# A change to a kernel

A Trainium2 kernel in raw Bass for eight cores. Each change is traced through the code before it is run; then its result is given, and at the end why.

## The inputs

From the reference program:

~~~python
kernel_name = 'mk_prb_d1_jaxref_1024_3d6b6d'
def setup_inputs(seed: int = 0):
    np.random.seed(seed)
    _w = jnp.asarray
    def _L0_attn_setup():
        import jax, jax.numpy as jnp
        import numpy as np
        D_K = 128
        key = jax.random.key(seed)
        ks = jax.random.split(key, 5)
        B, T, D = (4, 2048, 1024)
        scale = 0.02
        return {'x': jax.random.normal(ks[0], (B, T, D), dtype=jnp.float32), 'Wq': jax.random.normal(ks[1], (D, D_K), dtype=jnp.float32) * scale, 'Wk': jax.random.normal(ks[2], (D, D_K), dtype=jnp.float32) * scale, 'Wv': jax.random.normal(ks[3], (D, D_K), dtype=jnp.float32) * scale, 'Wo': jax.random.normal(ks[4], (D_K, D), dtype=jnp.float32) * scale}
    _L0_attn_in = _L0_attn_setup()
    def _L0_ffn_setup():
        import jax, jax.numpy as jnp
        import numpy as np
        B, S, D_MODEL, D_FF = (4, 2048, 1024, 4096)
        def _quantum_transform(hidden, theta, w_real, w_imag):
            imag = w_imag * jnp.sin(theta + hidden * 0.1)
            quantum_phase = jnp.cos(theta) * w_real + jnp.sin(theta) * w_imag
            return hidden + quantum_phase * imag * 0.1
        key = jax.random.key(seed)
        ks = jax.random.split(key, 8)
        return {'x': jax.random.normal(ks[0], (B, S, D_MODEL), dtype=jnp.float32), 'W1': jax.random.normal(ks[1], (D_MODEL, D_FF), dtype=jnp.float32) * (1.0 / np.sqrt(D_MODEL)), 'b1': jnp.zeros((D_FF,), dtype=jnp.float32), 'quantum_phases': jax.random.normal(ks[2], (D_FF,), dtype=jnp.float32) * (2.0 * np.pi), 'quantum_weights_real': jax.random.normal(ks[3], (D_FF,), dtype=jnp.float32) * 0.1, 'quantum_weights_imag': jax.random.normal(ks[4], (D_FF,), dtype=jnp.float32) * 0.1, 'W2': jax.random.normal(ks[5], (D_FF, D_MODEL), dtype=jnp.float32) * (1.0 / np.sqrt(D_FF)), 'b2': jnp.zeros((D_MODEL,), dtype=jnp.float32)}
    _L0_ffn_in = _L0_ffn_setup()
    _d = {
        "L0_attn_x": _L0_attn_in["x"],
        "L0_attn_Wq": _L0_attn_in["Wq"],
        "L0_attn_Wk": _L0_attn_in["Wk"],
        "L0_attn_Wv": _L0_attn_in["Wv"],
        "L0_attn_Wo": _L0_attn_in["Wo"],
        "L0_ffn_W1": _L0_ffn_in["W1"],
        "L0_ffn_b1": _L0_ffn_in["b1"],
        "L0_ffn_quantum_phases": _L0_ffn_in["quantum_phases"],
        "L0_ffn_quantum_weights_real": _L0_ffn_in["quantum_weights_real"],
        "L0_ffn_quantum_weights_imag": _L0_ffn_in["quantum_weights_imag"],
        "L0_ffn_W2": _L0_ffn_in["W2"],
        "L0_ffn_b2": _L0_ffn_in["b2"],
    }
    _x0 = _d["L0_attn_x"]
    _d["L0_attn_x"] = jax.random.normal(jax.random.fold_in(jax.random.key(seed), 1), (16, 2048, 1024), dtype=_x0.dtype)
    del _x0
    return _d
~~~

## The kernel

This version passes the check below. Parts that the changes do not touch are left out, as marked.

~~~python
import math
import numpy as np
import ml_dtypes
from contextlib import ExitStack
import concourse.bass as bass
import concourse.mybir as mybir
from concourse.bass_utils import run_bass_kernel_spmd
F32 = mybir.dt.float32
BF16 = mybir.dt.bfloat16
AF = mybir.ActivationFunctionType
ALU = mybir.AluOpType
AX = mybir.AxisListType
NCORE = 8
T = 2048
D = 1024
DK = 128
DFF = 4096
NSEQ = 2
NTOK = NSEQ * T
NCD = D // 128
NCF = DFF // 128
GT = 256
NG = NTOK // GT
GPS = T // GT
QSCALE = float(DK) ** -0.5
LNEPS = 1e-5
LAG = 5
NRB = 12
XBAR = 4
WARM = 140
VMASK = 6
RELU_ACT = 16
HEAD = 4
NWIDE = 8
PIECES = (1,) * 20 + (2,) * 6
G0 = 4
NSUP = (NG - G0) // 2
HALF = NCF // 2
S0 = G0 * NCF
NW = S0 + NSUP * NCF
SEND = S0 + 2 * NCF * NSUP
NRING = 5
STAGED_AT = 55
KEPT_AT = 104
PLAIN_AT = 86
NPIECE = len(PIECES)
FIRST = [sum(PIECES[:p]) for p in range(NPIECE)]
PIECE_OF = [p for p in range(NPIECE) for _ in range(PIECES[p])]
MAGIC = 1.5 * 2.0 ** 23
PI_HI = 3.140625
PI_LO = math.pi - PI_HI
UNITS = [(0, c) for c in range(HEAD)]
# ... lines 53 to 57 left out
NU = len(UNITS)
UNIT_OF = {gc: u for u, gc in enumerate(UNITS)}
LAST_UNIT = {g: UNIT_OF[g, NCF - 1] if g < G0 else S0 + NCF * ((g - G0) // 2 + 1) - 1
             for g in range(NG)}
PASSES = [(g, a, b) for a, b in ((0, 6), (6, 12), (12, 18), (18, 25), (25, 32))
          for g in range(2)]
PASSES += [(g, 0, NCF) for g in range(2, G0)]
TURNS = [(UNIT_OF[g, c], c == a, c == b - 1, b == NCF)
         for g, a, b in PASSES for c in range(a, b)]
QK_AT = {20: 0, 28: 1, 37: 2}
QK_AT.update({32 * (g - 1) + 3: g for g in range(XBAR - 1, NG)})
VV_AT = {slot + (1 if g < XBAR else 8): g for slot, g in QK_AT.items()}
LOGITS_AT, PROBS_T_AT, MOVE_AT, EXP_AT, PV_AT = {}, {}, {}, {}, {}
LOAD_AT, STATS_AT, NORM_AT, TRANS_AT, RES_LOAD_AT, B2_AT, WO_AT = {}, {}, {}, {}, {}, {}, {}
LAGS = {}
def n_keys(J):
    return (J % 16 + 1) * 128
def n_seg(J):
    return (J % 16) // 4 + 1
def seg_w(J, si):
    return min(n_keys(J) - si * 512, 512)
def usual_lag(slot):
    return 9 if slot < 62 else LAG
# ... lines 81 to 136 left out
TURNS_AT = second_turns()
PASS_START = [sum(b - a for _, a, b in PASSES[:p]) for p in range(11)]
WO_AFTER = {PASS_START[6] + 2: 0, PASS_START[7] + 2: 1}
# ... lines 140 to 154 left out
TURN_DONE, BANK_DONE, EVICTED = count_turns()
TURN_CALL = {n: ns[-1] for slot in TURNS_AT for ns in TURNS_AT[slot] for n in ns}
PASS_OF_TURN = [p for p, (g, a, b) in enumerate(PASSES) for _ in range(a, b)]
PASS_LAST = [sum(b - a for _, a, b in PASSES[:p + 1]) - 1 for p in range(len(PASSES))]
def ring_of_acts():
    free, buf, given = [(i, None) for i in range(NRB)], {}, {}
    for slot in range(NU + 4):
        done = {HEAD - 1: range(0, HEAD - 1)}.get(slot, range(slot - 1, slot))
        for u in done:
            if 0 <= u < NU and slot >= HEAD - 1:
                buf[u], given[u] = free.pop(0)
        for ns in TURNS_AT.get(slot, []):
            for n in ns:
                free.append((buf[TURNS[n][0]], ns[-1]))
    return buf, given
RB_OF, RB_GIVEN = ring_of_acts()
def on_act(u):
    return (4 <= u < RELU_ACT and u % 2 == 0) or u >= STAGED_AT + 1
ACT_RELUS = [u for u in range(NW) if on_act(u)]
DVE_RELUS = [u for u in range(NU) if not on_act(u)]
RELU_NO = {u: i + 1 for us in (ACT_RELUS, DVE_RELUS) for i, u in enumerate(us)}
# ... lines 176 to 193 left out
LN_BUF, RES_BUF = tiles_in_memory()
RES_X = {t: t for t in range(4)}
RES_X.update({t: RES_BUF[t][0] for t in RES_BUF})
def numbered(keys):
    return {key: i + 1 for i, key in enumerate(keys)}
LOGITS_NO = numbered(LOGITS_AT[s] for s in sorted(LOGITS_AT))
PROBS_T_NO = numbered(key for s in sorted(PROBS_T_AT) for key in PROBS_T_AT[s])
# ... lines 201 to 215 left out
LN_LAND, RES_LAND = count_loads()
def count_stores():
    n, at = [0] * 5, {}
    for tile in range(2 * G0):
        n[RES_X[tile]] += 1
        at[tile] = n[RES_X[tile]]
    return at, n
STORE_NO, STORES = count_stores()
# ... lines 224 to 226 left out
    def attention(slot):
        if slot in QK_AT:
            uses.append(("qk", QK_AT[slot]))
        if slot in VV_AT:
            uses.append(("vv", VV_AT[slot]))
        if slot in LOGITS_AT:
            uses.append(("logits",) + LOGITS_AT[slot])
        for key in PROBS_T_AT.get(slot, []):
            uses.append(("probs_t",) + key)
        if slot in PV_AT:
            uses.append(("pv", PV_AT[slot]))
# ... lines 238 to 245 left out
    before = {key: uses[n - 2] if n >= 2 else None for n, key in enumerate(uses)}
    return bank, before
A_BANK, A_BEFORE = banks_of_attention()
CHAINS = (3, 6, 4, 2, 5, 7, 1)
PIPE = {(s, m): (7 * s + j) % 2 for s in range(NSUP) for j, m in enumerate(CHAINS)}
OUT_OF = {3: ((0, 1, 1), (1, 1, 1)), 6: ((1, 1, 1),), 4: ((1, 0, 1), (0, 0, 1)),
          2: ((1, 0, 1), (1, 1, -1)), 5: ((0, 1, 1), (0, 0, -1)), 7: ((0, 0, 1),),
          1: ((1, 1, 1), (0, 0, 1))}
LAST_OF = {m: "o" if m in (6, 2, 5, 7) else HALF - 1 for m in CHAINS}
SUM_OF = {6: ("21", "11", -1), 2: ("21", "22", 1), 5: ("11", "12", 1), 7: ("12", "22", -1),
          1: ("11", "22", 1)}
LHS_OF = {3: "11", 4: "22", 6: "z6", 2: "21", 5: "z5", 7: "12", 1: "11"}
# ... lines 258 to 272 left out
def start_of(s, c):
    return S0 + 2 * (NCF * s + c)
def ready(s, m, c):
    if c == "o":
        return start_of(s, 0) + (45 if m in (6, 2) else 13)
    if m == 3:
        return start_of(s, c) + 6
    if m == 4:
        return start_of(s, HALF + c) + 6
    return start_of(s, (0 if m == 6 else HALF) + c // 2 * 2 + 1) + 8
LAST_OUT = {(1, 0): 2, (0, 1): 5, (1, 1): 1, (0, 0): 1}
def items_in_time():
# ... lines 285 to 288 left out
    def may_go(s, m, c, tiles):
        j = 7 * s + CHAINS.index(m)
        return ready(s, m, c) <= slot and (c != 0 or empty.get(j - 2, 0) <= slot)
    def chain_ends(s, m, tiles):
        to = slot
# ... lines 294 to 316 left out
ITEM_LIST = [(slot, item) for slot in sorted(ITEMS_AT) for item in ITEMS_AT[slot]]
ITEM_NO, ITEM_SLOT = {}, {}
for _n, (_slot, _item) in enumerate(ITEM_LIST):
    ITEM_NO[_item[:3]], ITEM_SLOT[_item[:3]] = _n + 1, _slot
TILE_NO = {item[:3] + (t,): (n + 1, slot) for n, (slot, item) in enumerate(ITEM_LIST)
           for t in item[3]}
FIRST_SLOT = {}
for _slot, _item in ITEM_LIST:
    FIRST_SLOT.setdefault(_item[:3], _slot)
LAST_SLOT = max(ITEMS_AT) + 8
SUMS_AT = {}
# ... lines 328 to 332 left out
SUM_NO = numbered(key for slot in sorted(SUMS_AT) for key in SUMS_AT[slot])
PLAIN_OUTS = len(EVICTED)
OUT_NO = {key: PLAIN_OUTS + n for key, n in
          numbered(key for slot in sorted(OUTS_AT) for key in OUTS_AT[slot]).items()}
OUTS_OF = {(s, t, r, h): sorted((k for k in OUT_NO if k[0] == s and k[2:5] == (t, r, h)),
                                key=OUT_NO.get)
           for s in range(NSUP) for t in range(2) for r in range(2) for h in range(2)}
QUARTERS = [(t, r, h) for r, h in ((0, 1), (1, 1), (1, 0), (0, 0)) for t in range(2)]
# ... lines 341 to 344 left out
LATE = (1,)
# ... lines 346 to 361 left out
RING_PLACE, RING_AT = blocks_of_weights()
TAIL_AT = {}
# ... lines 364 to 367 left out
BUILDS_AT = {}
# ... lines 369 to 373 left out
BUILD_NO = numbered(key for slot in sorted(BUILDS_AT) for key in BUILDS_AT[slot])
NBUILD = len(BUILD_NO)
NSTAGE = 5
STAGE_OF = [n % NSTAGE if n < 25 else (0, 1, 2, 4)[(n - 25) % 4] for n in range(2 * HALF)]
STAGE_USES = [STAGE_OF.count(i) for i in range(NSTAGE)]
STAGE_TURN = [STAGE_OF[:n].count(STAGE_OF[n]) for n in range(2 * HALF)]
# ... lines 380 to 413 left out
XN_COL = NCF * D
RB_AT = XN_COL + 3 * NCD * GT
STACK = RB_AT + NRB * GT + 512
GRANULE, GIVEN, MOST = granules()
R_X = (2, 5, 1, 4)
R_BEFORE = (5, None, 6, 7)
def build_nc():
    nc = bass.Bass("TRN2", target_bir_lowering=False)
    def dram(name, shape, dt=F32, kind="ExternalInput"):
        return nc.dram_tensor(name, shape, dt, kind=kind).ap()
# ... lines 424 to 434 left out
    with ExitStack() as ctx:
        def sbuf(name, shape, dt=F32):
            return ctx.enter_context(nc.sbuf_tensor(name, shape, dt))
        def psum(name, shape, dt=F32):
            return ctx.enter_context(nc.psum_tensor(name, shape, dt))
        def sem(name):
            return ctx.enter_context(nc.semaphore(name))
        W1_sb = sbuf("W1_sb", [128, NCD * DFF], BF16)
        stack = sbuf("stack", [128, STACK], BF16)
        W2_sb = stack[:, 0:NCF * D]
        Wqkv_sb = sbuf("Wqkv_sb", [128, 3 * NCD * DK], BF16)
        Wq_sb, Wk_sb, Wv_sb = (Wqkv_sb[:, i * NCD * DK:(i + 1) * NCD * DK]
# ... lines 447 to 454 left out
        X = [sbuf(f"X{i}", [128, D])[:] for i in range(5)]
# ... lines 456 to 461 left out
        Q_fm = sbuf("Q_fm", [128, GT], BF16)
        K_fm = sbuf("K_fm", [128, T], BF16)
        V_tm = sbuf("V_tm", [128, T], BF16)
        lg = sbuf("lg", [128, T])
        pr = sbuf("pr", [128, T], BF16)
        pT = sbuf("pT", [128, T], BF16)
        diag = sbuf("diag", [128, 128], BF16)
        o_fm = [sbuf(f"o_fm{i}", [128, GT], BF16)[:] for i in range(3)]
        rb = [stack[:, RB_AT + i * GT:RB_AT + (i + 1) * GT] for i in range(NRB)]
        ss2 = sbuf("ss2", [128, 2 * GT], BF16)
        ss = [ss2[:, i * GT:(i + 1) * GT] for i in range(2)]
        u22 = sbuf("u22", [128, 2 * GT])
        u2 = [u22[:, i * GT:(i + 1) * GT] for i in range(2)]
        ss_wide = [ss2[:], stack[:, SS_COL:SS_COL + 2 * GT]]
        u2_wide = [u22[:], stack[:, U2_COL:U2_COL + 4 * GT].bitcast(F32)]
        b2_sb = stack[:, B2_COL:B2_COL + 2 * D].bitcast(F32)
        WoS_sb = stack[:, WOS_COL:WOS_COL + 512]
        bn = [sbuf(f"bn{i}", [128, 12]) for i in range(2)]
        mv4 = sbuf("mv4", [128, 4])
        rs4 = sbuf("rs4", [128, 4])
        mv = [mv4[:, 2 * i:2 * i + 2] for i in range(2)]
        rs = [rs4[:, 2 * i:2 * i + 2] for i in range(2)]
        mx = sbuf("mx", [128, 8])
        sm4 = sbuf("sm4", [128, 4])
        sm = [sm4[:, 2 * i:2 * i + 2] for i in range(2)]
        psO = [psum(f"psO{i}", [128, 512]) for i in range(4)]
        psW = [psum(f"psW{i}", [128, 512]) for i in range(2)]
        psA = [psum(f"psA{i}", [128, 512]) for i in range(2)]
        s_ones = sem("s_ones")
        s_angle = sem("s_angle")
        s_trig = sem("s_trig")
        s_phase = sem("s_phase")
        s_first = sem("s_first")
        s_second = sem("s_second")
        s_tr = sem("s_tr")
        s_qk = sem("s_qk")
        s_vv = sem("s_vv")
        s_logits = sem("s_logits")
        s_prt = sem("s_prt")
        s_pv = sem("s_pv")
        s_wo = sem("s_wo")
        s_sin = sem("s_sin")
        s_relu_act = sem("s_relu_act")
        s_relu_dve = sem("s_relu_dve")
        s_k = sem("s_k")
        s_v = sem("s_v")
        s_exp = sem("s_exp")
        s_pt = sem("s_pt")
        s_o = sem("s_o")
        s_xn_act = sem("s_xn_act")
        s_xn_dve = sem("s_xn_dve")
        s_u = sem("s_u")
        s_stats = sem("s_stats")
        s_eps = sem("s_eps")
        s_pow = sem("s_pow")
        s_norm = sem("s_norm")
        s_seen = sem("s_seen")
        s_own = sem("s_own")
        s_max = sem("s_max")
        s_sum = sem("s_sum")
        s_diag = sem("s_diag")
        s_evict = sem("s_evict")
        s_item = sem("s_item")
        s_zsum = sem("s_zsum")
        s_build = sem("s_build")
        s_wos = sem("s_wos")
        l_stage = [sem(f"l_stage{i}") for i in range(NSTAGE)]
        l_kept = [sem(f"l_kept{q}") for q in range(4)]
        l_plain = [sem(f"l_plain{i}") for i in range(2)]
        l_ring = [sem(f"l_ring{i}") for i in range(NRING)]
        l_tail = {m: sem(f"l_tail{m}") for m in LATE}
        l_rx = [[sem(f"l_rx{r}{h}") for h in range(2)] for r in range(2)]
        l_b2sb = sem("l_b2sb")
        s_b2 = sem("s_b2")
        l_ro = [[sem(f"l_ro{r}{h}") for h in range(2)] for r in range(2)]
        l_const = sem("l_const")
        l_idn = sem("l_idn")
        l_mask = sem("l_mask")
        l_wqkv = sem("l_wqkv")
        l_wo = sem("l_wo")
        l_xt = sem("l_xt")
        l_pt = sem("l_pt")
        l_b2 = [sem(f"l_b2_{i}") for i in range(5)]
        l_w1 = [sem(f"l_w1_{i}") for i in range(NPIECE)]
        l_w2 = [sem(f"l_w2_{i}") for i in range(NPIECE)]
        l_x = [sem(f"l_x{i}") for i in range(5)]
        l_h = [sem(f"l_h{i}") for i in range(4)]
        l_o = [[sem(f"l_o{i}{h}") for h in range(2)] for i in range(5)]
        b1c = fp_sb[:, 0:NCF]
        thc = fp_sb[:, NCF:2 * NCF]
        wrc = fp_sb[:, 2 * NCF:3 * NCF]
        wic = fp_sb[:, 3 * NCF:4 * NCF]
        tmp = [lg[:, i * NCF:(i + 1) * NCF] for i in range(6)]
        first_bank = psW + psO + psA
        first_sines = [ss[0], ss[1]] + [
            lg[:, 256 + 128 * i:384 + 128 * i].bitcast(BF16) for i in range(NWIDE - 2)]
        def bank_of_unit(u):
            return first_bank[u] if u < NWIDE else psW[u % 2]
        def sines_of_unit(u):
            return first_sines[u] if u < NWIDE else ss[u % 2]
        def unit_before(u):
            return u - NWIDE if u < NWIDE + 2 else u - 2
        def w1_block(c, k):
            p = PIECE_OF[c]
            at = FIRST[p] * D + (k * PIECES[p] + c - FIRST[p]) * 128
            return W1_sb[:, at:at + 128]
        def tokens_of(g):
            if g < G0:
                return xn[g % 3]
            return (xn[1], xn[2], xn_e, xn[0])[(g - G0) % 4]
        def o_of(g):
            if g < G0:
                return o_fm[g % 2]
            return o_fm[2] if g % 2 else o_fm[(g - G0) // 2 % 2]
        def granule(s, key, b):
            at = GRANULE[s, key, b]
            return stack[:, at:at + 512]
        def granule_given(e, s, key, b):
            kind, what = GIVEN[s, key, b]
            if kind == "kept":
                e.wait_ge(l_kept[what // 4], 16 * 4)
            elif kind == "turn":
                left_w2(e, what)
            elif kind == "item":
                e.wait_ge(s_item, ITEM_NO[what])
            else:
                e.wait_ge(s_zsum, SUM_NO[what])
        def left_w2(e, c):
            e.wait_ge(s_second, TURN_DONE[TURN_CALL[NU - NCF + c]])
            e.wait_ge(s_build, NBUILD)
            e.wait_ge(l_plain[0], 16 * 4)
            e.wait_ge(l_plain[1], 16 * 4)
        def staged(n, count=1):
            i, at = STAGE_OF[n // 2], n % 2 * 512
            if i < 2:
                pair = lg[:, 1024 + 512 * i:1536 + 512 * i].bitcast(BF16)
            else:
                pair = (pT, K_fm, V_tm)[i - 2][:, 1024:2048]
            return pair[:, at:at + 512 * count]
        def stages_left(e, *places):
            for i in places:
                e.wait_ge(l_stage[i], 16 * STAGE_USES[i])
        def ws_block(m, q):
            at = (CHAINS.index(m) * 4 + q) * 128
            return ws[at:at + 128, :]
        def weights_of(s, m, c):
            if s == NSUP - 1 and m in LATE:
                at = LATE.index(m) * 8 * D + c * 512
                return W1_sb[:, at:at + 512]
            at = RING_COL + RING_PLACE[s, m, c // 4][0] * 2048 + c % 4 * 512
            return stack[:, at:at + 512]
        def tile_at(s, t, r):
            return 2 * (G0 + 2 * s + r) + t
        def xn_columns(tile):
            g, tt = divmod(tile, 2)
            return tokens_of(g).rearrange("p (k n) -> p k n", k=NCD)[
                :, :, tt * 128:(tt + 1) * 128]
        def normed(tile):
            return {1: pr[:, 0:D], 2: pr[:, D:2 * D],
                    3: lg[:, 1024:1536].bitcast(BF16)}.get(tile, xn_tm[:])
        def bank_emptied(key):
            kind = key[0]
            if kind == "tr":
                return (s_xn_act, key[1] + 1) if key[1] < 3 else (s_xn_dve, key[1] - 2)
            if kind == "unit":
                return s_u, key[1] + 1
            if kind == "qk":
                return s_k, key[1] + 1
            if kind == "vv":
                return s_v, key[1] + 1
            if kind == "logits":
                return s_seen, LOGITS_NO[key[1:]]
            if kind == "probs_t":
                return s_pt, PROBS_T_NO[key[1:]]
            return s_o, key[1] + 1
        def tensor(e):
            def idle_work(n):
                for _ in range(n):
                    e.matmul(psO[3][:, 0:128], diag[:], diag[:], start=True, stop=True,
                             skip_group_check=True)
            def take_bank(*key):
                if A_BEFORE[key] is not None:
                    e.wait_ge(*bank_emptied(A_BEFORE[key]))
                return psA[A_BANK[key]]
            def transpose_tokens(tile):
                e.wait_ge(s_norm, tile + 1)
                if tile == 0:
                    e.wait_ge(l_idn, 16)
                ps = take_bank("tr", tile)[:].bitcast(BF16)
                tm = normed(tile)
                for k in range(NCD):
                    mm = e.transpose(ps[:, k * 128:(k + 1) * 128],
                                     tm[:, k * 128:(k + 1) * 128], idn_sb[:])
                mm.then_inc(s_tr, 1)
            def wait_tokens(g):
                if g == 0:
                    e.wait_ge(s_xn_act, 2)
                elif g == 1:
                    e.wait_ge(s_xn_act, 3)
                    e.wait_ge(s_xn_dve, 1)
                elif g < XBAR:
                    e.wait_ge(s_xn_dve, 2 * g - 1)
                else:
                    e.wait_ge(l_xt, 16 * (2 * (g - XBAR) + 2))
            def first_wide(w):
                s, c = divmod(w - S0, NCF)
                if c == 0:
                    wait_tokens(G0 + 2 * s + 1)
                e.wait_ge(s_u, w - 1)
                for k in range(NCD):
                    mm = e.matmul(
                        psW[w % 2][:], w1_block(c, k), xs[s % 2][:, :, k, :],
                        start=(k == 0), stop=(k == NCD - 1), skip_group_check=True)
                mm.then_inc(s_first, 1)
            def product(s, m, c, tiles):
                if c == "o":
                    g = G0 + 2 * s + (m in (6, 2))
                    e.wait_ge(s_o, 2 * g + 2)
                    if m in (6, 7):
                        e.wait_ge(s_wos, 1)
                    lhs = o_of(g)
                    rhs = {6: WoS_sb, 7: WoS_sb, 2: Wo_sb[:, 0:512], 5: Wo_sb[:, 512:D]}[m]
                else:
                    if m == 3:
                        e.wait_ge(s_relu_act, RELU_NO[S0 + NCF * s + c])
                    elif m == 4:
                        e.wait_ge(s_relu_act, RELU_NO[S0 + NCF * s + HALF + c])
                    elif c % 2 == 0:
                        e.wait_ge(s_zsum, SUM_NO[s, m, c // 2])
                    if s == NSUP - 1 and m in LATE:
                        if c == 0:
                            e.wait_ge(l_tail[m], 16 * 4)
                    elif c % 4 == 0:
                        i, turn = RING_PLACE[s, m, c // 4]
                        e.wait_ge(l_ring[i], 16 * turn)
                    at = c % 2 * 256
                    lhs = granule(s, LHS_OF[m], c // 2)[:, at:at + 256]
                    rhs = weights_of(s, m, c)
                for t in tiles:
                    if c == 0:
                        bank_left(s, m, t)
# ... lines 703 to 705 left out
            def bank_left(s, m, t):
                j = 7 * s + CHAINS.index(m) - 2
                if j < 0:
                    e.wait_ge(s_evict, EVICTED[NU - 1, 2 * PIPE[s, m] + t])
                else:
                    last = CHAINS[j % 7]
                    e.wait_ge(s_evict, max(OUT_NO[k] for k in OUT_NO if k[:3] == (j // 7, last, t)))
            def first(u):
                g, c = UNITS[u]
                bank = bank_of_unit(u)
                if c == FIRST[PIECE_OF[c]] and (g == 0 or (g == 1 and UNIT_OF[0, c] > u)):
                    e.wait_ge(l_w1[PIECE_OF[c]], 16)
                if c == 0:
# ... lines 719 to 728 left out
            def queries_keys(g):
                wait_tokens(g)
                if g == 0:
                    e.wait_ge(l_wqkv, 16)
                ps = take_bank("qk", g)
                for col, w in ((0, Wq_sb), (GT, Wk_sb)):
                    for k in range(NCD):
                        mm = e.matmul(
                            ps[:, col:col + GT], w[:, k * DK:(k + 1) * DK],
                            tokens_of(g)[:, k * GT:(k + 1) * GT], start=(k == 0),
                            stop=(k == NCD - 1), skip_group_check=True)
                mm.then_inc(s_qk, 1)
            def values(g):
                ps = take_bank("vv", g)
                for tt in range(2):
                    for k in range(NCD):
                        mm = e.matmul(
                            ps[:, tt * 128:(tt + 1) * 128],
                            tokens_of(g)[:, k * GT + tt * 128:k * GT + (tt + 1) * 128],
                            Wv_sb[:, k * DK:(k + 1) * DK], start=(k == 0),
                            stop=(k == NCD - 1), skip_group_check=True)
                mm.then_inc(s_vv, 1)
# ... lines 751 to 767 left out
            def probs_t(J, si):
                w = seg_w(J, si)
                e.wait_ge(s_diag, J + 1)
                ps = take_bank("probs_t", J, si)
                for c in range(w // 128):
                    mm = e.matmul(
                        ps[:, c * 128:(c + 1) * 128],
                        pr[:, si * 512 + c * 128:si * 512 + (c + 1) * 128], diag[:],
                        start=True, stop=True, skip_group_check=True)
                mm.then_inc(s_prt, 1)
# ... lines 778 to 791 left out
            def attention(slot):
                if slot in QK_AT:
                    queries_keys(QK_AT[slot])
                if slot in VV_AT:
                    values(VV_AT[slot])
                if slot in LOGITS_AT:
                    logits(*LOGITS_AT[slot])
                for key in PROBS_T_AT.get(slot, []):
                    probs_t(*key)
                if slot in PV_AT:
                    weighted(PV_AT[slot])
            def attention_out(g):
                if g == 0:
                    e.wait_ge(l_wo, 16)
                e.wait_ge(s_o, 2 * g + 2)
                for i in range(4):
                    tt, h = divmod(i, 2)
                    mm = e.matmul(
                        psO[i][:], o_of(g)[:, tt * 128:(tt + 1) * 128],
                        Wo_sb[:, h * 512:(h + 1) * 512], start=False, stop=False,
                        skip_group_check=True)
                mm.then_inc(s_wo, 1)
            def second(ns):
# ... lines 815 to 821 left out
                for i in range(4):
# ... lines 823 to 827 left out
                    for u in us:
                        c = UNITS[u][1]
                        mm = e.matmul(
                            psO[i][:], rb[RB_OF[u]][:, tt * 128:(tt + 1) * 128],
                            W2_sb[:, c * D + h * 512:c * D + (h + 1) * 512],
                            start=begins and u == us[0], stop=ends and u == us[-1],
                            skip_group_check=True)
                    if ends or i == 3:
                        mm.then_inc(s_second, 1)
                if ns[-1] in WO_AFTER:
# ... lines 838 to 866 left out
        def vector(e):
# ... lines 868 to 882 left out
            def normalise(tile, buf):
                i = tile % 2
                e.wait_ge(s_pow, tile + 1)
                if 4 <= tile <= 2 * XBAR:
                    e.wait_ge(s_tr, 1 if tile == 4 else tile)
                elif tile > 2 * XBAR:
                    e.wait_ge(l_xt, 16 * (tile - 2 * XBAR))
                e.tensor_scalar(normed(tile), X[buf], mv[i][:, 0:1], rs[i][:, 1:2],
                                ALU.subtract, ALU.mult).then_inc(s_norm, 1)
            def copy_tokens(tile):
                e.wait_ge(s_tr, tile + 1)
                if tile >= 6:
                    e.wait_ge(s_first, LAST_UNIT[tile // 2 - 3] + 1)
                src = psA[A_BANK["tr", tile]][:].bitcast(BF16).rearrange(
                    "p (k n) -> p k n", k=NCD)
                e.tensor_copy(xn_columns(tile), src).then_inc(s_xn_dve, 1)
            def relu(u):
                c = UNITS[u][1]
                e.wait_ge(s_u, u + 1)
                if RB_GIVEN[u] is not None:
                    e.wait_ge(s_second, TURN_DONE[RB_GIVEN[u]])
                e.tensor_scalar(rb[RB_OF[u]], u2[u % 2], b1c[:, c:c + 1], 0.0,
                                ALU.add, ALU.max).then_inc(s_relu_dve, 1)
            def hidden(u):
                c = UNITS[u][1]
                e.wait_ge(s_sin, u + 1)
                if u >= 2:
                    if on_act(u - 2):
                        e.wait_ge(s_relu_act, RELU_NO[u - 2])
                    else:
                        e.wait_ge(s_relu_dve, RELU_NO[u - 2])
                e.scalar_tensor_tensor(
                    u2[u % 2], sines_of_unit(u), Rp_sb[:, c:c + 1],
                    bank_of_unit(u)[:, 0:GT], ALU.mult, ALU.add).then_inc(s_u, 1)
            def unit(u):
                if u >= 1 and not on_act(u - 1):
                    relu(u - 1)
                hidden(u)
            def hidden_wide(w):
                c = (w - S0) % NCF
                e.wait_ge(s_sin, w + 1)
                e.wait_ge(s_relu_act, RELU_NO[max(w - 2, S0 - 1)])
                if w == S0 + 1:
                    left_w2(e, U2_COL // D)
                e.scalar_tensor_tensor(
                    u2_wide[w % 2], ss_wide[w % 2], Rp_sb[:, c:c + 1], psW[w % 2][:],
                    ALU.mult, ALU.add).then_inc(s_u, 1)
            def build(m, c):
                block = lambda r, h: W2_sb[:, (HALF * r + c) * D + h * 512:
                                           (HALF * r + c) * D + (h + 1) * 512]
                n = BUILD_NO[m, c] - 1
# ... lines 934 to 949 left out
            def combine(s, m, b):
                x, y, sign = SUM_OF[m]
                e.wait_ge(s_relu_act, RELU_NO[S0 + NCF * s + (0 if m == 6 else HALF) + 2 * b + 1])
                if m in (6, 5):
                    granule_given(e, s, LHS_OF[m], b)
                else:
                    e.wait_ge(s_zsum, SUM_NO[s, {2: 6, 7: 5, 1: 5}[m], b])
                if m == 1:
                    e.wait_ge(s_item, ITEM_NO[s, 4, 2 * b + 1])
                e.tensor_tensor(granule(s, LHS_OF[m], b), granule(s, x, b), granule(s, y, b),
                                ALU.add if sign > 0 else ALU.subtract).then_inc(s_zsum, 1)
            def add_out(s, m, t, r, h, sign):
                key = (s, m, t, r, h, sign)
                mine = OUTS_OF[s, t, r, h]
                before = mine.index(key)
                e.wait_ge(s_item, TILE_NO[s, m, LAST_OF[m], t][0])
                if before:
                    e.wait_ge(s_evict, OUT_NO[mine[before - 1]])
                else:
                    e.wait_ge(s_b2, B2_QUARTER_NO[s, t, r, h])
                cols = X[R_X[2 * r + t]][:, h * 512:(h + 1) * 512]
                e.tensor_tensor(cols, cols, psO[2 * PIPE[s, m] + t][:],
                                ALU.add if sign > 0 else ALU.subtract).then_inc(s_evict, 1)
# ... lines 973 to 1015 left out
            def attention(slot):
                if slot == 22:
                    e.wait_ge(s_tr, 4)
                if slot in LOGITS_AT:
                    see_logits(*LOGITS_AT[slot])
                if slot in EXP_AT:
                    normalise_probs(EXP_AT[slot])
            def evict(ns):
                g = UNITS[TURNS[ns[0]][0]][0]
                for i in range(4):
                    tt, h = divmod(i, 2)
                    tile = 2 * g + tt
                    buf = RES_X[tile]
                    e.wait_ge(s_second, BANK_DONE[ns[-1], i])
                    if TURNS[ns[-1]][3]:
                        e.wait_ge(l_b2[buf], 16 * B2_NO[tile])
                    e.tensor_tensor(X[buf][:, h * 512:(h + 1) * 512], psO[i][:],
                                    X[buf][:, h * 512:(h + 1) * 512],
                                    ALU.add).then_inc(s_evict, 1)
# ... lines 1035 to 1084 left out
                if slot in TRANS_AT and TRANS_AT[slot] < 2 * XBAR:
                    copy_tokens(TRANS_AT[slot])
                if slot >= 64:
                    attention(slot)
                for key in BUILDS_AT.get(slot, []):
                    build(*key)
                if slot == S0 - 1:
                    left_w2(e, WOS_COL // D)
                    e.tensor_tensor(WoS_sb, Wo_sb[:, 0:512], Wo_sb[:, 512:D],
                                    ALU.add).then_inc(s_wos, 1)
                for ns in TURNS_AT.get(slot, []):
                    if TURNS[ns[-1]][2]:
                        evict(ns)
        def scalar(e):
            def copy_tokens(tile):
                e.wait_ge(s_tr, tile + 1)
                src = psA[A_BANK["tr", tile]][:].bitcast(BF16).rearrange(
                    "p (k n) -> p k n", k=NCD)
                e.copy(xn_columns(tile), src).then_inc(s_xn_act, 1)
            def sines(u):
                c = UNITS[u][1]
                e.wait_ge(s_first, u + 1)
                if u == 0:
                    e.wait_ge(s_phase, 5)
                if u >= NWIDE:
                    e.wait_ge(s_u, unit_before(u) + 1)
                e.activation(sines_of_unit(u), bank_of_unit(u)[:, 0:GT], AF.Sin, scale=0.1,
                             bias=ph_sb[:, c:c + 1]).then_inc(s_sin, 1)
            def relu(u):
                c = UNITS[u][1]
                e.wait_ge(s_u, u + 1)
                if RB_GIVEN[u] is not None:
                    e.wait_ge(s_second, TURN_DONE[RB_GIVEN[u]])
                e.activation(rb[RB_OF[u]], u2[u % 2], AF.Relu,
                             bias=b1c[:, c:c + 1]).then_inc(s_relu_act, 1)
            def sines_wide(w):
                c = (w - S0) % NCF
                e.wait_ge(s_first, w + 1)
                e.wait_ge(s_u, max(w - 1, S0))
                if w == S0 + 1:
                    left_w2(e, SS_COL // D)
                e.activation(ss_wide[w % 2], psW[w % 2][:], AF.Sin, scale=0.1,
                             bias=ph_sb[:, c:c + 1]).then_inc(s_sin, 1)
            def relu_wide(w):
                s, c = divmod(w - S0, NCF)
                lo, hi = ("11", "21") if c < HALF else ("12", "22")
                b, i = divmod(c % HALF, 2)
                if i == 0:
                    granule_given(e, s, lo, b)
                    granule_given(e, s, hi, b)
                e.wait_ge(s_u, w + 1)
                at = GRANULE[s, lo, b]
                apart = GRANULE[s, hi, b] - at
                row = granule(s, lo, b).ap[0]
                acts = bass.AP(stack, at + i * GT, [list(row), [apart, 2], [1, GT]])
                e.activation(acts, u2_wide[w % 2].rearrange("p (a n) -> p a n", a=2), AF.Relu,
                             bias=b1c[:, c:c + 1]).then_inc(s_relu_act, 1)
            def queries_keys(g):
                if g == G0:
                    stages_left(e, 3)
                ps = psA[A_BANK["qk", g]]
                pos = (g % GPS) * GT
                e.wait_ge(s_qk, g + 1)
                e.activation(Q_fm[:], ps[:, 0:GT], AF.Copy, scale=QSCALE)
                e.copy(K_fm[:, pos:pos + GT], ps[:, GT:2 * GT]).then_inc(s_k, 1)
            def values(g):
                if g == G0:
                    stages_left(e, 4)
                pos = (g % GPS) * GT
                e.wait_ge(s_vv, g + 1)
                e.copy(V_tm[:, pos:pos + GT],
                       psA[A_BANK["vv", g]][:, 0:GT]).then_inc(s_v, 1)
            def probs_t(J, si):
                w = seg_w(J, si)
                e.wait_ge(s_prt, PROBS_T_NO[J, si])
                e.copy(pT[:, si * 512:si * 512 + w],
                       psA[A_BANK["probs_t", J, si]][:, 0:w]).then_inc(s_pt, 1)
            def weighted(J):
                g, half = divmod(J, 2)
                e.wait_ge(s_pv, J + 1)
                if 2 <= g < G0 + 1:
                    e.wait_ge(s_wo, g - 1)
                elif g == G0 + 2:
                    e.wait_ge(s_wo, G0)
                elif g > G0 + 1:
                    back = 1 if g % 2 else 2
                    s = (g - G0) // 2 - back
                    for m in (6, 2) if g % 2 else (5, 7):
                        e.wait_ge(s_item, ITEM_NO[s, m, "o"])
                e.copy(o_of(g)[:, half * 128:(half + 1) * 128],
                       psA[A_BANK["pv", J]][:, 0:128]).then_inc(s_o, 1)
            def exponentials(J):
                n = n_keys(J)
                e.preload_act_table_set("exp_and_others")
                e.wait_ge(s_max, J + 1)
                if J == 0:
                    e.wait_ge(s_tr, 3)
                elif J <= 2 * (XBAR - 1):
                    e.wait_ge(s_prt, PROBS_T_NO[J - 1, n_seg(J - 1) - 1])
                else:
                    e.wait_ge(l_pt, 16 * (J - 2 * (XBAR - 1)))
                e.activation(pr[:, 0:n], lg[:, 0:n], AF.Exp, bias=mx[:, 5:6],
                             accum_out=sm[J % 2][:, 0:1]).then_inc(s_exp, 1)
                e.preload_act_table_set("trig_and_small")
            def attention(slot):
                past = slot if slot <= S0 else slot - 1
                if past in QK_AT:
                    queries_keys(QK_AT[past])
                if past in VV_AT:
                    values(VV_AT[past])
                for key in PROBS_T_AT.get(slot, []):
                    probs_t(*key)
                if past in PV_AT:
                    weighted(PV_AT[past])
                if slot in EXP_AT:
                    exponentials(EXP_AT[slot])
            def load_ring(block, n):
                s, m, q = block
                i, turn = RING_PLACE[block]
                if n is None:
                    e.wait_ge(l_kept[i // 2], 16 * 4)
                else:
                    e.wait_ge(s_item, n)
                if s == 0:
                    if m == 1:
                        e.wait_ge(l_kept[q], 16 * 4)
                    elif m in (2, 5):
                        e.wait_ge(l_plain[m == 5], 16 * 4)
                    else:
                        stages_left(e, *range(NSTAGE))
                at = RING_COL + i * 2048
                e.dma_start(stack[:, at:at + 2048], ws_block(m, q)).then_inc(l_ring[i], 16)
            e.dma_start(idn_sb[:], idn).then_inc(l_idn, 16)
            for tile in range(4):
                e.dma_start(X[tile][:, 512:D],
                            x_in[tile * 128:(tile + 1) * 128, 512:D]).then_inc(l_x[tile], 16)
            e.preload_act_table_set("trig_and_small")
            e.wait_ge(s_angle, 4)
            e.activation(tmp[2], tmp[1], AF.Sin)
            e.activation(tmp[3], tmp[1], AF.Sin, bias=fc_sb[:, 0:1]).then_inc(s_trig, 1)
            copy_tokens(0)
            copy_tokens(1)
            for slot in range(LAST_SLOT):
                if slot < NU:
                    sines(slot)
                elif S0 < slot <= SEND and slot % 2 == 0:
                    sines_wide((slot + S0) // 2 - 1)
                if slot == HEAD - 1:
                    copy_tokens(2)
                if HEAD <= slot <= NU and on_act(slot - 1):
                    relu(slot - 1)
                if S0 + 4 <= slot <= SEND + 2 and slot % 2 == 0:
                    relu_wide((slot + S0) // 2 - 2)
                attention(slot)
                for block, n in RING_AT.get(slot - 1, []):
                    load_ring(block, n)
        def gpsimd(e):
            def load_w1(*pieces):
                for p in pieces:
                    cols = NCD * PIECES[p] * 128
                    src = w1[FIRST[p] * 128 * D:FIRST[p] * 128 * D + 128 * cols].rearrange(
                        "(p c) -> p c", p=128)
                    e.dma_start(W1_sb[:, FIRST[p] * D:FIRST[p] * D + cols],
                                src).then_inc(l_w1[p], 16)
            def load_w2(*pieces):
                for p in pieces:
                    cols = PIECES[p] * D
                    src = w2[FIRST[p] * 128 * D:FIRST[p] * 128 * D + 128 * cols].rearrange(
                        "(p c) -> p c", p=128)
                    e.dma_start(W2_sb[:, FIRST[p] * D:FIRST[p] * D + cols],
                                src).then_inc(l_w2[p], 16)
            def power(tile):
                i = tile % 2
                e.wait_ge(s_eps, tile + 1)
                e.tensor_tensor(rs[i][:, 1:2], rs[i][:, 0:1], fc_sb[:, 1:2],
                                ALU.pow).then_inc(s_pow, 1)
            def add_b2(tile):
                buf = RES_X[tile]
                if tile >= 4:
                    e.wait_ge(l_x[buf], 16 * RES_LAND[tile])
                e.dma_start(X[buf], b2rep, accum_op=ALU.add).then_inc(l_b2[buf], 16)
            e.wait_ge(l_h[0], 16)
            e.wait_ge(l_x[0], 16)
            load_w1(0, 1, 2)
            e.wait_ge(l_const, 16)
            power(0)
            load_w1(3)
            power(1)
            load_w1(4, 5, 6)
            power(2)
            load_w2(0)
            power(3)
            load_w2(1)
            load_w1(7)
            load_w2(2, 3, 4, 5)
            load_w1(8, 9, 10, 11)
            e.dma_start(Wqkv_sb[:], wqkv).then_inc(l_wqkv, 16)
            load_w1(12)
            load_w2(6, 7)
            load_w1(13)
            load_w2(8, 9, 10, 11)
            load_w1(14, 15, 16, 17, 18)
            load_w2(12, 13)
            load_w1(19)
            load_w2(14, 15, 16, 17)
            load_w1(20)
            e.dma_start(Wo_sb[:], wo).then_inc(l_wo, 16)
            load_w1(21, 22)
            load_w2(18, 19, 20)
            load_w1(23)
            load_w2(21, 22)
            load_w1(24, 25)
            load_w2(23, 24, 25)
            for slot in range(LAST_SLOT):
                if slot in STATS_AT:
                    power(STATS_AT[slot])
                if slot in B2_AT:
                    add_b2(B2_AT[slot])
                for s, t, r, h in QUARTER_B2_AT.get(slot, []):
                    cols = X[R_X[2 * r + t]][:, h * 512:(h + 1) * 512]
                    e.wait_ge(l_b2sb, 16)
                    e.wait_ge(l_rx[r][h], 32 * (s + 1))
                    e.tensor_tensor(cols, cols, b2_sb[:, h * 512:(h + 1) * 512],
                                    ALU.add).then_inc(s_b2, 1)
                for ns in TURNS_AT.get(slot, []):
                    if ns[-1] in B2_AFTER:
                        g = B2_AFTER[ns[-1]]
                        for tt in range(2):
                            e.wait_ge(s_evict, EVICTED[PASS_LAST[6 + g], 2 * tt + 1])
                            add_b2(2 * g + tt)
        def sync(e):
            def load_x(tile, buf):
                e.dma_start(X[buf],
                            x_in[tile * 128:(tile + 1) * 128, :]).then_inc(l_x[buf], 16)
            def wait_emptied(buf, by):
                kind, tile = by
                if kind == "norm":
                    e.wait_ge(s_norm, tile + 1)
                else:
                    e.wait_ge(l_o[buf][0], 16 * STORE_NO[tile])
                    e.wait_ge(l_o[buf][1], 16 * STORE_NO[tile])
            def keep_plain(half, q):
                row = HALF * half + 4 * q
                for p in range(PIECE_OF[row], PIECE_OF[row + 3] + 1):
                    e.wait_ge(l_w2[p], 16)
                src = W2_sb[:, row * D:(row + 4) * D].rearrange("p (c n) -> p c n", c=4)[
                    :, :, half * 512:(half + 1) * 512]
                dst = ws_block(5 if half else 2, q).rearrange("p (c n) -> p c n", c=4)
                e.dma_start(dst, src).then_inc(l_plain[half], 16)
            def keep_built(m, c):
                if m != 1 and c % 2 == 0:
                    return
                n = BUILD_NO[m, c] - 1
                e.wait_ge(s_build, n + 1)
                dst = ws_block(m, c // 4)[:, c % 4 * 512:(c % 4 + 1) * 512]
                if m != 1:
                    dst = ws_block(m, c // 4)[:, (c - 1) % 4 * 512:(c % 4 + 1) * 512]
                    e.dma_start(dst, staged(n - 1, 2)).then_inc(l_stage[STAGE_OF[n // 2]], 16)
                else:
                    e.dma_start(dst, W2_sb[:, c * D:c * D + 512]).then_inc(l_kept[c // 4], 16)
            def move_tokens(tile):
                e.wait_ge(s_norm, tile + 1)
                if tile // 2 == G0 + 2:
                    left_w2(e, NCF - 1)
                else:
                    e.wait_ge(s_first, LAST_UNIT[tile // 2 - (3 if tile // 2 < G0 + 2 else 4)] + 1)
                e.dma_start_transpose(xn_columns(tile), xn_tm[:]).then_inc(l_xt, 16)
            def move_probs(J):
                n = n_keys(J)
                dst = pT[:, 0:n].rearrange("p (c q) -> p c q", q=128)
                e.wait_ge(s_diag, J + 1)
                e.wait_ge(s_pv, J)
                if J == 2 * G0:
                    stages_left(e, 2)
                e.dma_start_transpose(dst, pr[:, 0:n]).then_inc(l_pt, 16)
            def load_tail(m, q, j, c):
                e.wait_ge(s_first, S0 + NCF * (NSUP - 1) + c + 1)
                at = j * 8 * D + q * 2048
                e.dma_start(W1_sb[:, at:at + 2048], ws_block(m, q)).then_inc(l_tail[m], 16)
            def load_quarter(s, t, r, h):
                i = 2 * r + t
                if s > 0:
                    e.wait_ge(l_ro[r][h], 32 * s)
                elif R_BEFORE[i] is None:
                    left_w2(e, X5_COL // D)
                    left_w2(e, X5_COL // D + 1)
                else:
                    wait_emptied(R_X[i], ("stored", R_BEFORE[i]))
                tile = tile_at(s, t, r)
                e.dma_start(X[R_X[i]][:, h * 512:(h + 1) * 512],
                            x_in[tile * 128:(tile + 1) * 128, h * 512:(h + 1) * 512]).then_inc(
                                l_rx[r][h], 16)
            def store_quarter(s, t, r, h):
                i = 2 * r + t
                tile = tile_at(s, t, r)
                e.wait_ge(s_evict, OUT_NO[OUTS_OF[s, t, r, h][-1]])
                e.dma_start(out[tile * 128:(tile + 1) * 128, h * 512:(h + 1) * 512],
                            X[R_X[i]][:, h * 512:(h + 1) * 512]).then_inc(l_ro[r][h], 16)
            def store(ns):
                g = UNITS[TURNS[ns[0]][0]][0]
                for i in range(4):
                    tt, h = divmod(i, 2)
                    tile = 2 * g + tt
                    buf = RES_X[tile]
                    e.wait_ge(s_evict, EVICTED[ns[-1], i])
                    e.dma_start(out[tile * 128:(tile + 1) * 128, h * 512:(h + 1) * 512],
                                X[buf][:, h * 512:(h + 1) * 512]).then_inc(l_o[buf][h], 16)
            e.dma_start(fp_sb[:], fpar).then_inc(l_const, 16)
            for tile in range(4):
                e.dma_start(X[tile][:, 0:512],
                            x_in[tile * 128:(tile + 1) * 128, 0:512]).then_inc(l_h[tile], 16)
            e.dma_start(mask_sb[:], maskd).then_inc(l_mask, 16)
            for slot in range(LAST_SLOT):
                if slot == 16:
                    e.wait_ge(s_u, 15)
                    load_x(4, 4)
                if slot in LOAD_AT:
                    buf, by = LN_BUF[LOAD_AT[slot]]
                    wait_emptied(buf, by)
                    load_x(LOAD_AT[slot], buf)
                if slot in TRANS_AT and TRANS_AT[slot] >= 2 * XBAR:
                    move_tokens(TRANS_AT[slot])
                if slot in MOVE_AT:
                    move_probs(MOVE_AT[slot])
                if slot == S0 + 8:
                    left_w2(e, B2_COL // D)
                    left_w2(e, B2_COL // D + 1)
                    e.dma_start(b2_sb, b2rep).then_inc(l_b2sb, 16)
                if slot in RES_LOAD_AT:
                    buf, by = RES_BUF[RES_LOAD_AT[slot]]
                    wait_emptied(buf, by)
                    load_x(RES_LOAD_AT[slot], buf)
                for ns in TURNS_AT.get(slot, []):
                    if TURNS[ns[-1]][2] and TURNS[ns[-1]][3]:
                        store(ns)
                for key in BUILDS_AT.get(slot - 1, []):
                    keep_built(*key)
                if 0 <= slot - PLAIN_AT < 32 and (slot - PLAIN_AT) % 4 == 0:
                    half, q = divmod((slot - PLAIN_AT) // 4, 4)
                    keep_plain(half, q)
                for late in TAIL_AT.get(slot, []):
                    load_tail(*late)
                for key in STORE_OUT_AT.get(slot, []):
                    store_quarter(*key)
                for key in QUARTER_AT.get(slot, []):
                    load_quarter(*key)
            for r in range(2):
                for h in range(2):
                    e.wait_ge(l_ro[r][h], 32 * NSUP)
            for buf in range(5):
                for h in range(2):
                    e.wait_ge(l_o[buf][h], 16 * STORES[buf])
        with nc.Block() as block:
            @block.sync
            def _(e):
                sync(e)
            @block.gpsimd
            def _(e):
                gpsimd(e)
            @block.vector
            def _(e):
                vector(e)
            @block.scalar
            def _(e):
                scalar(e)
            @block.tensor
            def _(e):
                tensor(e)
    return nc
def kernel(L0_attn_x, L0_attn_Wq, L0_attn_Wk, L0_attn_Wv, L0_attn_Wo,
           L0_ffn_W1, L0_ffn_b1, L0_ffn_quantum_phases,
           L0_ffn_quantum_weights_real, L0_ffn_quantum_weights_imag,
           L0_ffn_W2, L0_ffn_b2):
    f32 = lambda a: np.ascontiguousarray(np.asarray(a, dtype=np.float32))
    x = f32(L0_attn_x)
    wq, wk, wv, wo = f32(L0_attn_Wq), f32(L0_attn_Wk), f32(L0_attn_Wv), f32(L0_attn_Wo)
    w1, w2 = f32(L0_ffn_W1), f32(L0_ffn_W2)
    b2 = f32(L0_ffn_b2)
    def by_piece(w, axes):
        return np.concatenate([np.ascontiguousarray(
            w(slice(128 * FIRST[p], 128 * (FIRST[p] + PIECES[p]))).transpose(axes)
        ).reshape(-1) for p in range(NPIECE)])
# ... lines 1467 to 1495 left out
~~~

## The check

Each version is built for the chip and then run in the instruction-level simulator with its race detector on. The run must end, and the outputs must be finite and agree with the reference within bounds. A version can fail by a data race, a semaphore race, a deadlock, NaN or inf, wrong values, a read of memory that it has not written, or a refusal by the build. The simulator fills memory that was never written with NaN and refuses most reads of bytes that still belong to an earlier tile.

## Change 1, to the kernel above

~~~diff
--- before.py
+++ after.py
@@ -1202,12 +1202,12 @@
                 s, m, q = block
                 i, turn = RING_PLACE[block]
                 if n is None:
-                    e.wait_ge(l_kept[i // 2], 16 * 4)
+                    e.wait_ge(l_kept[i // 2], 16)
                 else:
                     e.wait_ge(s_item, n)
                 if s == 0:
                     if m == 1:
-                        e.wait_ge(l_kept[q], 16 * 4)
+                        e.wait_ge(l_kept[q], 16)
                     elif m in (2, 5):
                         e.wait_ge(l_plain[m == 5], 16 * 4)
                     else:
@@ -1332,16 +1332,18 @@
                 dst = ws_block(5 if half else 2, q).rearrange("p (c n) -> p c n", c=4)
                 e.dma_start(dst, src).then_inc(l_plain[half], 16)
             def keep_built(m, c):
-                if m != 1 and c % 2 == 0:
+                if (m != 1 and c % 2 == 0) or (m == 1 and c % 4 < 3):
                     return
                 n = BUILD_NO[m, c] - 1
                 e.wait_ge(s_build, n + 1)
-                dst = ws_block(m, c // 4)[:, c % 4 * 512:(c % 4 + 1) * 512]
                 if m != 1:
                     dst = ws_block(m, c // 4)[:, (c - 1) % 4 * 512:(c % 4 + 1) * 512]
                     e.dma_start(dst, staged(n - 1, 2)).then_inc(l_stage[STAGE_OF[n // 2]], 16)
                 else:
-                    e.dma_start(dst, W2_sb[:, c * D:c * D + 512]).then_inc(l_kept[c // 4], 16)
+                    src = W2_sb[:, (c - 3) * D:(c + 1) * D].rearrange("p (c n) -> p c n", c=4)[
+                        :, :, 0:512]
+                    dst = ws_block(m, c // 4).rearrange("p (c n) -> p c n", c=4)
+                    e.dma_start(dst, src).then_inc(l_kept[c // 4], 16)
             def move_tokens(tile):
                 e.wait_ge(s_norm, tile + 1)
                 if tile // 2 == G0 + 2:
~~~

### Trace

1. The hunks in order.
   - `load_ring`, `n is None`: the wait on `l_kept[i // 2]` falls from 64 to 16.
   - `load_ring`, `s == 0` and `m == 1`: the wait on `l_kept[q]` falls from 64 to 16.
   - `keep_built`, guard: for `m == 1`, only c = 3, 7, 11 and 15 now go on.
   - `keep_built`, body: the unconditional `dst` line goes. For `m == 1`, one DMA copies four rows of `W2_sb`, columns 0:512 of each, into `ws_block(1, c // 4)` and adds 16 to `l_kept[c // 4]`.

2. New operands for c = 3. The source is `W2_sb[:, 0:4096]` viewed as [128, 4, 1024], cut to [128, 4, 512]. The destination is `ws[at:at + 128, :]` viewed as [128, 4, 512]. `load_ring` copies a `ws_block` into 2048 columns, so its width is 4 x 512 and the shapes agree. For c = 15 the source is columns 12288:16384, within `NCF * D` = 32768. The partition comes from dim 0 only and no cast is involved. `keep_plain` issues the same form from the same queue. Block columns `j * 512` receive row `c - 3 + j`, which is where the four separate copies put them.

3. Are rows 0 to 2 built when the copy for c = 3 starts? The line is `e.wait_ge(s_build, n + 1)` with `n = BUILD_NO[m, c] - 1`, so the copy waits for the number of build (1, 3). `BUILD_NO` follows `BUILDS_AT`, whose filling lines are left out. If c ascends for m = 1, the count covers the earlier three rows. The printed lines do not settle the order, so this stays a small open point.

4. For `m != 1`: c even still returns, and c odd sets `dst` inside its own branch. The removed line was overwritten there before, so nothing changes. The `l_stage` counts are untouched.

5. Increments of `l_kept[q]`. Before: c = 4q to 4q + 3 each added 16, giving 64. After: only c = 4q + 3 adds 16. The semaphore is created by `sem(f"l_kept{q}")`, and the only printed increment is in `keep_built`. HALF is 16, and each (1, c) counts once. The final value is 16 for each q = 0 to 3.

6. The two `load_ring` waits at 16 match that final value. The Trainium skill's DMA page states that the full 16 of one DMA means all its data has landed. With one DMA per semaphore, the partial counts of several DMAs cannot mix. These two waits are sound.

7. Does any other wait on `l_kept` remain? Yes, in `granule_given`, outside the diff: `if kind == "kept":` then `e.wait_ge(l_kept[what // 4], 16 * 4)`. It still asks for 64 from a semaphore that now stops at 16. If it is executed, it never passes.

8. Is it executed? Callers are `relu_wide`, for the lo and hi granules at each even i, on the scalar queue, and `combine` for m = 6 and 5 on the vector queue. `kind, what = GIVEN[s, key, b]` comes from `granules()`, which is left out, so the exact keys are not visible.
   The printed lines do show what the kind is for. The index `what // 4` is a row number grouped as in `l_kept[c // 4]`, so it names one of rows 0 to 15.
   `load_ring` with `n is None` waits for `l_kept[i // 2]`. With NRING = 5 and two rows per 2048-column place, that maps to row groups 0, 0, 1, 1, 2, as for a ring over ten rows. Other rows of the sixteen would then be open to granules.
   `left_w2`, used for kind "turn", waits on `s_second`, `s_build` and `l_plain` but not `l_kept`. It therefore cannot guard columns that the kept copies read, and a first use of such columns needs the "kept" kind.

9. Consequence if such a key exists at s = 0. Suppose the scalar queue reaches the wait in `relu_wide`. It stops there; `s_relu_act` no longer advances, so `hidden_wide`, `combine` and the products that wait for it stop. The sync queue then waits in `store_quarter` for `s_evict`, and at its end for `l_ro`. Nothing else adds to `l_kept`, so no schedule frees it. A stop in `combine` holds the vector queue in the same way.

10. Weighing. The new copy has legal operands and its new waits match its increment; the build order of rows in step 3 is a lesser open point. The fault ranked first is the unchanged wait for 64 in `granule_given` against a final 16. It is certain once any granule is of kind "kept", which the branch and the missing `l_kept` wait in `left_w2` make very likely. The forecast is a hang.

Verdict before the run: it deadlocks (chance of passing: 4 in 100).

### Result

The version deadlocked.

~~~text
DeadlockException: Deadlock detected!
simulate(): machine quiescent with 5 timeline(s) still parked — deadlock:
  Core 0: ACT is stuck at I-5163 (EventSemaphore, just before kernel.py:1140): l_kept2 (Sem145) is 16 and must be >= 64. Everything found on this core that adds to it has run; SP I-230 (DMACopy, kernel.py:1346) is the last in program order.
  Core 0: PL is stuck at I-760 (EventSemaphore, just before kernel.py:1259): s_eps (Sem125) is 13 and must be >= 14. DVE I-2116 (TensorScalarPtr, kernel.py:881) would add 1, but comes 49 instructions after I-2067, where DVE is stuck; 18 more instructions would add to it.
  Core 0: PE is stuck at I-9558 (EventSemaphore, just before kernel.py:760): s_k (Sem116) is 5 and must be >= 6. ACT I-5169 (TensorCopy, kernel.py:1149) would add 1, but comes 6 instructions after I-5163, where ACT is stuck; 10 more instructions would add to it.
  Core 0: DVE is stuck at I-2067 (EventSemaphore, just before kernel.py:985): s_logits (Sem109) is 18 and must be >= 19. PE I-9560 (Matmult, kernel.py:760) would add 1, but comes 2 instructions after I-9558, where PE is stuck; 61 more instructions would add to it.
  Core 0: SP is stuck at I-266 (EventSemaphore, just before kernel.py:1361): s_diag (Sem132) is 10 and must be >= 11. DVE I-2094 (TensorScalarPtr, kernel.py:1007) would add 1, but comes 27 instructions after I-2067, where DVE is stuck; 21 more instructions would add to it.
~~~

## Trying a fix

Step 7 of the trace found this fault. ACT waits before kernel.py:1140, likely in `relu_wide`, for `l_kept2` >= 64 while it holds 16, its final value: the unchanged `16 * 4` in `granule_given`. PL, PE, DVE and SP wait downstream. The repair asks for 16 there too.

~~~diff
--- before.py
+++ after.py
@@ -580,5 +580,5 @@
             kind, what = GIVEN[s, key, b]
             if kind == "kept":
-                e.wait_ge(l_kept[what // 4], 16 * 4)
+                e.wait_ge(l_kept[what // 4], 16)
             elif kind == "turn":
                 left_w2(e, what)
~~~

Each `l_kept` semaphore now ends at 16, and all three printed waits on it ask for 16, so ACT passes. That count means the one DMA over four rows has landed, so granules over those rows stay protected. The remaining risk is the build order: the copy waits for the build of its last row only, which is sound if c ascends for m = 1. A left-out wait on `l_kept` is also possible, but unlikely. Chance of passing: 88 in 100.

The patched version passed the check.

The run passed, so the deadlock is gone; the patched version was not run on a chip. The patch cures the fault: 16 is the full count of the one merged DMA, so the wait still holds the granule until the copy has landed. It gives up no overlap and no part of the change. The build order rests on the left-out lines that fill `BUILDS_AT`.

## Why change 1 failed

The deciding rule is arithmetic from the code, confirmed by the message: a wait above the largest total that its semaphore can reach never passes. A chip would hang too, because nothing else printed increments `l_kept`. In the kernel before the change, each q had four copies of 16, so its total met the wait in `granule_given`.

The trace in hindsight. The forecast was right. Step 7 decided it, by finding the wait that the change left behind, and step 5 supplied the total of 16. Step 9 is false in "The sync queue then waits in `store_quarter` for `s_evict`": SP stops earlier, in `move_probs`, at `s_diag` 10 against 11, because DVE is held at `s_logits` 18 against 19 behind PE's wait for `s_k`. Step 8 rested on the left-out `granules`; the result settles it, since ACT did meet a "kept" key for rows 8 to 11. The stop through `combine` in step 9 was not the one that the run showed. The build order left open in step 3 raised no complaint in the patched version, whose copies keep the same wait; the left-out `BUILDS_AT` lines would show it.

To carry over. When several DMAs on one semaphore are merged into fewer, list every wait on that semaphore, those in helper functions outside the diff included, and compare each threshold with the new largest total.
